# RWKV time mixing followed by a top-two mixture-of-experts layer

A Trainium2 kernel in Tile, and a series of changes to it. Each change is traced through the code, then its result is given.

The kernel walks blocks of `TB` = 512 tokens, with tiles sized for `D` = `F` = 256 and `E` = 8, so that the widest PSUM tiles fill one bank and `NPAIR` is 28. Pass `i` finishes block `i - 1` (`post`, `route`) and starts block `i` (`front`, `gates`, `recur`), so projections, scans and routing of two blocks overlap. `route` picks two experts per token and scatters each token's row into the DRAM tensor `rows`, in pages of 128 rows that belong to one expert pair. `page` loads one page, reads its expert pair from row 0, applies both experts and scatters the result into `out`, where `SKIP` in `TOK` exceeds the bounds check. Tile orders all engines through tile accesses, and `tc.manual_schedule` keeps the listed engines in code order.

## The inputs

The reference program's inputs, by name, type and shape:

~~~text
L0_attn_x: float32 [8, 2048, 256]
L0_attn_time_decay: float32 [256]
L0_attn_time_first: float32 [256]
L0_attn_time_mix_k: float32 [1, 1, 256]
L0_attn_time_mix_v: float32 [1, 1, 256]
L0_attn_time_mix_r: float32 [1, 1, 256]
L0_attn_Wk: float32 [256, 256]
L0_attn_Wv: float32 [256, 256]
L0_attn_Wr: float32 [256, 256]
L0_attn_Wo: float32 [256, 256]
L0_ffn_router_w: float32 [256, 8]
L0_ffn_w1: float32 [8, 256, 256]
L0_ffn_w2: float32 [8, 256, 256]
L0_ffn_shared_gate_up: float32 [256, 512]
L0_ffn_shared_down: float32 [256, 256]
L0_ffn_shared_gate_w: float32 [256, 1]
~~~

## The kernel

This version passes the check below.

~~~python
from contextlib import ExitStack
import concourse.bass as bass
import concourse.tile as tile
from concourse import mybir
from concourse.ap import dram_disjoint_views
from concourse.masks import make_identity
from concourse._compat import with_exitstack
F32 = mybir.dt.float32
F32R = mybir.dt.float32r
BF16 = mybir.dt.bfloat16
I32 = mybir.dt.int32
U32 = mybir.dt.uint32
AF = mybir.ActivationFunctionType
ALU = mybir.AluOpType
AX = mybir.AxisListType
PE = mybir.EngineType.PE
SP = mybir.EngineType.SP
ACT = mybir.EngineType.Activation
P = 128
EPS = 1e-5
FLOOR = -1.0e30
SKIP = 1 << 20
@with_exitstack
def tile_rwkv_then_moe(
    ctx: ExitStack,
    tc: tile.TileContext,
    x: bass.AP,
    time_decay: bass.AP,
    time_first: bass.AP,
    mix_k: bass.AP,
    mix_v: bass.AP,
    mix_r: bass.AP,
    Wk: bass.AP,
    Wv: bass.AP,
    Wr: bass.AP,
    Wo: bass.AP,
    router_w: bass.AP,
    w1: bass.AP,
    w2: bass.AP,
    shared_gate_up: bass.AP,
    shared_down: bass.AP,
    shared_gate_w: bass.AP,
    out: bass.AP,
):
    nc = tc.nc
    B, T, D = x.shape
    E, _, F = w1.shape
    TB = 512
    NT = TB // P
    KC = D // P
    FC = F // P
    NBS = T // TB
    NB = B * NBS
    NTOK = B * T
    NPAIR = E * (E - 1) // 2
    NPAGE = (NTOK - NPAIR) // P + NPAIR
    ROW = 2 * D + 8
    X1, SH, MEAN, RSTD, WLO, WHI, TOK, ELO, EHI = 0, D, 2 * D, 2 * D + 1, 2 * D + 2, 2 * D + 3, 2 * D + 4, 2 * D + 5, 2 * D + 6
    xf = x.flatten_outer_dims()
    of = out.flatten_outer_dims()
    rows = nc.dram_tensor("rows", ((NPAGE + 1) * P, ROW), F32).ap()
    rows_w = dram_disjoint_views(rows, 8)
    out_w = dram_disjoint_views(of, 8)
    const = ctx.enter_context(tc.tile_pool(name="const", bufs=1))
    wk_ = ctx.enter_context(tc.tile_pool(name="work", bufs=1))
    sm = ctx.enter_context(tc.tile_pool(name="small", bufs=2))
    pg = ctx.enter_context(tc.tile_pool(name="page", bufs=2))
    ps_a = ctx.enter_context(tc.tile_pool(name="ps_a", bufs=5, space=bass.MemoryType.PSUM))
    ps_b = ctx.enter_context(tc.tile_pool(name="ps_b", bufs=3, space=bass.MemoryType.PSUM))
    V, A, G = nc.vector, nc.scalar, nc.gpsimd
    xs = {}
    def load_x(i):
        xt = wk_.tile([P, NT, D], F32, tag="x_in", name=f"x_{i}", bufs=2)
        nc.sync.dma_start(xt, xf[i * TB : (i + 1) * TB, :].rearrange("(c p) d -> p c d", p=P))
        xs[i] = xt
    load_x(0)
    ident = const.tile([P, P], F32, tag="ident", name="ident")
    make_identity(nc, ident)
    nhalf = const.tile([P, NT], F32, tag="nhalf", name="nhalf")
    G.memset(nhalf, -0.5)
    def columns(src, name):
        t = const.tile([P, KC], F32, tag=name, name=name)
        G.dma_start(t, src.rearrange("(c p) -> p c", p=P))
        return t
    mixes = [columns(m.rearrange("a b d -> (a b d)"), n) for m, n in ((mix_k, "mk"), (mix_v, "mv"), (mix_r, "mr"))]
    u = columns(time_first, "u")
    w = columns(time_decay, "w")
    nw = const.tile([P, KC], F32, tag="nw", name="nw")
    V.tensor_scalar_min(w, w, 80.0)
    A.activation(w, w, AF.Exp)
    V.tensor_scalar_mul(nw, w, -1.0)
    def iota(shape, pattern, mult, base, name):
        i = const.tile(shape, I32, tag=name + "_i", name=name + "_i")
        G.iota(i, pattern=pattern, base=base, channel_multiplier=mult)
        return i
    tokens = iota([P, NTOK // P], [[P, NTOK // P]], 1, 0, "tokens")
    pair_i = iota([P, NPAIR], [[1, NPAIR]], 0, 1, "pair")
    pairs = const.tile([P, NPAIR], F32, tag="pairs", name="pairs")
    V.tensor_copy(pairs, pair_i)
    part_i = iota([P, 1], [[0, 1]], 1, 0, "part")
    part = const.tile([P, 1], F32, tag="part", name="part")
    V.tensor_copy(part, part_i)
    part128 = const.tile([P, 1], F32, tag="part128", name="part128")
    V.tensor_scalar_mul(part128, part, 128.0)
    ones_f = const.tile([P, P], F32, tag="ones_f", name="ones_f")
    G.memset(ones_f, 1.0)
    ones = const.tile([P, P], BF16, tag="ones", name="ones")
    G.memset(ones, 1.0)
    tri_f = const.tile([P, P], F32, tag="tri_f", name="tri_f")
    G.affine_select(tri_f, ones_f, pattern=[[1, P]], compare_op=ALU.is_gt, fill=0.0, base=0, channel_multiplier=-1)
    tri = const.tile([P, P], BF16, tag="tri", name="tri")
    V.tensor_copy(tri, tri_f)
    blank = const.tile([P, ROW], F32, tag="blank", name="blank")
    G.memset(blank, 0.0)
    G.memset(blank[:, TOK : TOK + 1].bitcast(I32), SKIP)
    cleared = 0
    def clear(upto):
        nonlocal cleared
        upto = min(upto, NPAGE + 1)
        n = upto - cleared
        if n > 0:
            nc.sync.dma_start(
                rows[cleared * P : upto * P, :].rearrange("(n p) d -> p n d", p=P),
                blank.unsqueeze(1).to_broadcast([P, n, ROW]),
            )
        cleared = upto
    def split(src, shape, name):
        hi = const.tile(shape, F32R, tag=name + "_hi", name=name + "_hi")
        lo = const.tile(shape, F32R, tag=name + "_lo", name=name + "_lo")
        A.copy(hi, src)
        V.tensor_tensor(lo, src, hi.bitcast(F32), ALU.subtract)
        return hi, lo
    def centered(t, chunks):
        s = sm.tile([P, len(chunks)], F32, tag="cs", name="cs")
        for n, c in enumerate(chunks):
            V.tensor_reduce(s[:, n : n + 1], c, AX.X, ALU.add)
        V.tensor_scalar_mul(s, s, 1.0 / D)
        for n, c in enumerate(chunks):
            V.tensor_scalar(c, c, s[:, n : n + 1], None, ALU.subtract)
    WT = []
    for n, W in (("WkT", Wk), ("WvT", Wv), ("WrT", Wr), ("WoT", Wo)):
        nat = wk_.tile([P, KC, D], F32, tag="xn", name=f"{n}_nat", bufs=2)
        nc.sync.dma_start(nat, W.rearrange("(c p) d -> p c d", p=P))
        wt = wk_.tile([P, KC, D], F32, tag="mix", name=f"{n}_t", bufs=2)
        pt = ps_a.tile([P, KC, D], F32, tag="a", name=f"{n}_ps")
        for dc in range(KC):
            for ec in range(KC):
                nc.tensor.transpose(pt[:, dc, ec * P : (ec + 1) * P], nat[:, ec, dc * P : (dc + 1) * P], ident)
        V.tensor_copy(wt, pt)
        if n == "WoT":
            centered(wt, [wt[:, c, :] for c in range(KC)])
        WT.append(split(wt, [P, KC, D], n))
    wr_f = const.tile([P, KC, E + 2], F32, tag="wr", name="wr")
    G.memset(wr_f, 0.0)
    G.dma_start(wr_f[:, :, 0:E], router_w.rearrange("(c p) e -> p c e", p=P))
    G.dma_start(wr_f[:, :, E : E + 1], shared_gate_w.rearrange("(c p) e -> p c e", p=P))
    wr = split(wr_f, [P, KC, E + 2], "wr")
    gu_f = wk_.tile([P, KC, 2 * F], F32, tag="mix", name="gu_f", bufs=2)
    nc.sync.dma_start(gu_f, shared_gate_up.rearrange("(c p) f -> p c f", p=P))
    wgu = split(gu_f, [P, KC, 2 * F], "wgu")
    dn_f = wk_.tile([P, FC, D], F32, tag="xn", name="dn_f", bufs=2)
    nc.sync.dma_start(dn_f, shared_down.rearrange("(c p) d -> p c d", p=P))
    centered(dn_f, [dn_f[:, c, :] for c in range(FC)])
    wdn = split(dn_f, [P, FC, D], "wdn")
    w1s = const.tile([P, E, KC, F], F32, tag="w1s", name="w1s")
    w2s = const.tile([P, E, FC, D], F32, tag="w2s", name="w2s")
    def load_experts():
        for e in range(E):
            nc.sync.dma_start(w1s[:, e], w1[e].rearrange("(c p) f -> p c f", p=P))
            nc.sync.dma_start(w2s[:, e], w2[e].rearrange("(c p) d -> p c d", p=P))
            centered(w2s, [w2s[:, e, c, :] for c in range(FC)])
    def small(shape, tag, name, dt=F32, bufs=None):
        return sm.tile(shape, dt, tag=tag, name=name, **({} if bufs is None else {"bufs": bufs}))
    def zero(shape, tag):
        t = small(shape, tag, tag + "_z")
        V.memset(t, 0.0)
        return t
    state = {}
    NP_ = [P, NPAIR]
    for n in ("R", "O", "F", "S"):
        state[n] = zero(NP_, n)
    state["opened"] = zero([P, 1], "opened0")
    state["filled"] = zero([P, 1], "filled0")
    state["q"] = zero([P, 1], "q")
    carried = {}
    def wide(tag, name, bufs=1, dt=F32):
        return wk_.tile([P, KC, TB], dt, tag=tag, name=name, bufs=bufs)
    def shifted(tag, i, first_value, bufs=1):
        if tag in carried and bufs == 1:
            t = carried[tag]
        else:
            t = wk_.tile([P, KC, TB + 1], F32, tag=tag, name=f"{tag}_{i}", bufs=bufs)
        if i % NBS == 0:
            V.memset(t[:, :, 0:1], first_value)
        else:
            V.tensor_copy(t[:, :, 0:1], carried[tag][:, :, TB : TB + 1])
        carried[tag] = t
        return t
    def inv_std(var, n, name):
        ve = small([P, NT], "ve", f"ve_{name}", bufs=4)
        rs = small([P, NT], "rs", f"rs_{name}", bufs=4)
        G.tensor_scalar(ve[:, :n], var, EPS, None, ALU.add)
        G.tensor_tensor(rs[:, :n], ve[:, :n], nhalf[:, :n], ALU.pow)
        return rs
    def moments(src, name):
        st = small([P, NT, 6], "st", f"st_{name}")
        mv = small([P, NT, 2], "mvar", f"mvar_{name}", bufs=3)
        for c in range(NT):
            V.bn_stats(st[:, c, :], src(c))
        for c in range(NT):
            V.bn_aggr(mv[:, c, :], st[:, c, :])
        return mv, inv_std(mv[:, :, 1], NT, name)
    def transposed(src, name):
        for kc in range(KC):
            pt = ps_a.tile([P, TB], F32, tag="a", name=f"tr_{name}_{kc}")
            for c in range(NT):
                nc.tensor.transpose(pt[:, c * P : (c + 1) * P], src[:, c, kc * P : (kc + 1) * P], ident)
            yield kc, pt
    def product(ps, pieces):
        todo = [(l[a], r[b]) for l, r in pieces for a, b in ((0, 0), (1, 0), (0, 1))]
        for n, (l, r) in enumerate(todo):
            nc.tensor.matmul(ps, l, r, start=(n == 0), stop=(n == len(todo) - 1))
    def cut(t, *idx):
        return tuple(h[idx] for h in t)
    ALL = slice(None)
    def project(W, src, oc, name):
        ps = ps_a.tile([P, TB], F32, tag="a", name=name)
        product(ps, [(cut(W, ALL, kc, slice(oc * P, (oc + 1) * P)), cut(src, ALL, kc, ALL)) for kc in range(KC)])
        return ps
    def to_tokens(src, W, name):
        for g in range(NT // 2):
            ps = ps_a.tile([P, 2, D], F32, tag="a", name=f"{name}_{g}")
            for s in range(2):
                c = 2 * g + s
                product(
                    ps[:, s, :],
                    [(cut(src, ALL, fc, slice(c * P, (c + 1) * P)), cut(W, ALL, fc, ALL)) for fc in range(FC)],
                )
            yield g, ps
    mid = {}
    def front(i):
        if i + 1 < NB:
            load_x(i + 1)
        xt = xs[i]
        mv, rs = moments(lambda c: xt[:, c, :], f"a{i}")
        xn = wk_.tile([P, NT, D], F32, tag="xn", name=f"xn_{i}", bufs=2)
        for c in range(NT):
            V.tensor_scalar(xn[:, c, :], xt[:, c, :], mv[:, c, 0:1], rs[:, c : c + 1], ALU.subtract, ALU.mult)
        xT = shifted("xT", i, 0.0, 2)
        for kc, pt in transposed(xn, f"a{i}"):
            A.copy(xT[:, kc, 1 : TB + 1], pt)
        last, cur = xT[:, :, 0:TB], xT[:, :, 1 : TB + 1]
        dx = wide("dx", f"dx_{i}")
        G.tensor_tensor(dx, cur, last, ALU.subtract)
        def mixed(n):
            t = wide("mix", f"mix{n}_{i}", bufs=2)
            for kc in range(KC):
                V.scalar_tensor_tensor(
                    t[:, kc, :], dx[:, kc, :], mixes[n][:, kc : kc + 1], last[:, kc, :], ALU.mult, ALU.add
                )
            hi = wide("mix_hi", f"mhi{n}_{i}", bufs=2, dt=F32R)
            lo = wide("mix_lo", f"mlo{n}_{i}", bufs=2, dt=F32R)
            A.copy(hi, t)
            G.tensor_tensor(lo, t, hi.bitcast(F32), ALU.subtract)
            return hi, lo
        m = mixed(0)
        pT = shifted("pT", i, FLOOR)
        d = wide("d", f"d_{i}")
        for kc in range(KC):
            k = project(WT[0], m, kc, f"k_{i}_{kc}")
            V.tensor_tensor_scan(
                pT[:, kc, 1 : TB + 1], nw[:, kc : kc + 1].to_broadcast([P, TB]), k, pT[:, kc, 0:1], ALU.add, ALU.max
            )
            V.tensor_tensor(d[:, kc, :], pT[:, kc, 0:TB], k, ALU.subtract)
        m = mixed(1)
        v = wide("v", f"v_{i}")
        for kc in range(KC):
            A.copy(v[:, kc, :], project(WT[1], m, kc, f"v_{i}_{kc}"))
        fa, fk, s = wide("fa", f"fa_{i}"), wide("fk", f"fk_{i}"), wide("s", f"s_{i}")
        for t, col, lim, op in ((fk, w, 0.0, ALU.max), (fa, w, 0.0, ALU.min), (s, u, 36.0, ALU.min)):
            for kc in range(KC):
                V.tensor_scalar(t[:, kc, :], d[:, kc, :], col[:, kc : kc + 1], lim, ALU.subtract, op)
        m = mixed(2)
        sr = wide("sr", f"sr_{i}")
        mid[i] = (v, fa, fk, s, m, sr)
    def gates(i):
        v, fa, fk, s, m, sr = mid[i]
        for kc in range(KC):
            A.activation(sr[:, kc, :], project(WT[2], m, kc, f"r_{i}_{kc}"), AF.Sigmoid)
    outs = {}
    def recur(i):
        v, fa, fk, s, m, sr = mid.pop(i)
        A.activation(fk, fk, AF.Exp, scale=-1.0)
        A.activation(fa, fa, AF.Exp)
        A.activation(s, s, AF.Exp)
        bT, aT = shifted("bT", i, 0.0), shifted("aT", i, 0.0)
        for kc in range(KC):
            V.tensor_tensor_scan(bT[:, kc, 1 : TB + 1], fa[:, kc, :], fk[:, kc, :], bT[:, kc, 0:1], ALU.mult, ALU.add)
        G.tensor_tensor(fk, fk, v, ALU.mult)
        den = wide("d", f"den_{i}")
        V.tensor_tensor(den, bT[:, :, 0:TB], s, ALU.mult)
        for kc in range(KC):
            V.tensor_tensor_scan(aT[:, kc, 1 : TB + 1], fa[:, kc, :], fk[:, kc, :], aT[:, kc, 0:1], ALU.mult, ALU.add)
        A.activation(den, den, AF.Ln, bias=1.0)
        V.tensor_tensor(s, aT[:, :, 0:TB], s, ALU.mult)
        A.activation(den, den, AF.Exp, scale=-1.0)
        G.tensor_tensor(s, s, v, ALU.add)
        G.tensor_tensor(sr, sr, den, ALU.mult)
        o = wide("mix", f"o_{i}", bufs=2)
        hi = wide("mix_hi", f"ohi_{i}", bufs=2, dt=F32R)
        lo = wide("mix_lo", f"olo_{i}", bufs=2, dt=F32R)
        V.tensor_tensor(o, s, sr, ALU.mult)
        A.copy(hi, o)
        V.tensor_tensor(lo, o, hi.bitcast(F32), ALU.subtract)
        outs[i] = (hi, lo)
    routed = {}
    def post(i):
        o = outs.pop(i)
        xt = xs.pop(i)
        row = wk_.tile([P, NT, ROW], F32, tag="row", name=f"row_{i}", bufs=2)
        ss = small([P, NT], "ss", f"ss_{i}")
        junk = wk_.tile([P, D], BF16, tag="junk", name=f"junk_{i}", bufs=1)
        for g, ps in to_tokens(o, WT[3], f"wo_{i}"):
            for q in range(2):
                c = 2 * g + q
                A.activation(junk, ps[:, q, :], AF.Square, scale=D**-0.5, accum_out=ss[:, c : c + 1])
            rs = inv_std(ss[:, 2 * g : 2 * g + 2], 2, f"b{i}_{g}")
            for q in range(2):
                c = 2 * g + q
                V.scalar_tensor_tensor(
                    row[:, c, X1 : X1 + D], ps[:, q, :], rs[:, q : q + 1], xt[:, c, :], ALU.mult, ALU.add
                )
        mv, rs = moments(lambda c: row[:, c, X1 : X1 + D], f"c{i}")
        xn = wk_.tile([P, NT, D], F32, tag="xn", name=f"xm_{i}", bufs=2)
        for c in range(NT):
            V.tensor_scalar(
                xn[:, c, :], row[:, c, X1 : X1 + D], mv[:, c, 0:1], rs[:, c : c + 1], ALU.subtract, ALU.mult
            )
        G.tensor_copy(row[:, :, MEAN : MEAN + 1], mv[:, :, 0:1])
        G.tensor_copy(row[:, :, RSTD], rs)
        x2 = (wide("x2_hi", f"x2h_{i}", dt=F32R), wide("x2_lo", f"x2l_{i}", dt=F32R))
        for kc, pt in transposed(xn, f"c{i}"):
            A.copy(x2[0][:, kc, :], pt)
            V.tensor_tensor(x2[1][:, kc, :], pt, x2[0].bitcast(F32)[:, kc, :], ALU.subtract)
        pl = ps_a.tile([P, NT, E + 2], F32, tag="a", name=f"lg_{i}")
        for c in range(NT):
            product(
                pl[:, c, :],
                [(cut(x2, ALL, kc, slice(c * P, (c + 1) * P)), cut(wr, ALL, kc, ALL)) for kc in range(KC)],
            )
        lg = small([P, NT, E + 2], "lg", f"lg_{i}")
        V.tensor_copy(lg, pl)
        h = wide("mix", f"h_{i}", bufs=2)
        hs = (wide("mix_hi", f"hhi_{i}", bufs=2, dt=F32R), wide("mix_lo", f"hlo_{i}", bufs=2, dt=F32R))
        for fc in range(FC):
            A.activation(h[:, fc, :], project(wgu, x2, fc, f"g_{i}_{fc}"), AF.Silu)
            V.tensor_tensor(h[:, fc, :], h[:, fc, :], project(wgu, x2, FC + fc, f"up_{i}_{fc}"), ALU.mult)
            A.copy(hs[0][:, fc, :], h[:, fc, :])
            G.tensor_tensor(hs[1][:, fc, :], h[:, fc, :], hs[0].bitcast(F32)[:, fc, :], ALU.subtract)
        routed[i] = (row, lg, hs)
    def route(i):
        row, lg, hs = routed.pop(i)
        clear(NPAIR + NT * (i + 1) if i + 1 < NB else NPAGE + 1)
        gate = small([P, NT, 1], "gate", f"gate_{i}")
        A.activation(gate, lg[:, :, E : E + 1], AF.Sigmoid)
        yield
        for g, ps in to_tokens(hs, wdn, f"sd_{i}"):
            for q in range(2):
                c = 2 * g + q
                A.activation(row[:, c, SH : SH + D], ps[:, q, :], AF.Copy, scale=gate[:, c, :])
        mx = small([P, NT, 8], "mx", f"mx_{i}")
        ix = small([P, NT, 8], "ix", f"ix_{i}", U32)
        for c in range(NT):
            V.max(mx[:, c, :], lg[:, c, 0:E])
        for c in range(NT):
            V.max_index(ix[:, c, :], mx[:, c, :], lg[:, c, 0:E])
        top = small([P, NT, 1], "top", f"top_{i}")
        V.tensor_copy(top, mx[:, :, 0:1])
        V.tensor_tensor(mx, mx, top.to_broadcast([P, NT, E]), ALU.subtract)
        A.activation(mx, mx, AF.Exp)
        tot = small([P, NT, 1], "tot", f"tot_{i}")
        V.tensor_reduce(tot, mx, AX.X, ALU.add)
        V.reciprocal(tot, tot)
        V.tensor_tensor(mx[:, :, 0:2], mx[:, :, 0:2], tot.to_broadcast([P, NT, 2]), ALU.mult)
        w0, w1_ = mx[:, :, 0:1], mx[:, :, 1:2]
        fi = small([P, NT, 2], "fi", f"fi_{i}")
        V.tensor_copy(fi, ix[:, :, 0:2])
        i0, i1 = fi[:, :, 0:1], fi[:, :, 1:2]
        pr = small([P, NT, 6], "pr", f"pr_{i}")
        lo, hi, sw, ta, tb, cd = (pr[:, :, n : n + 1] for n in range(6))
        V.tensor_tensor(lo, i0, i1, ALU.min)
        V.tensor_tensor(hi, i0, i1, ALU.max)
        V.tensor_tensor(sw, i0, i1, ALU.is_gt)
        V.scalar_tensor_tensor(ta, sw, 0.0, w0, ALU.is_equal, ALU.mult)
        V.tensor_tensor(tb, sw, w1_, ALU.mult)
        V.tensor_tensor(row[:, :, WLO : WLO + 1], ta, tb, ALU.add)
        V.scalar_tensor_tensor(ta, sw, 0.0, w1_, ALU.is_equal, ALU.mult)
        V.tensor_tensor(tb, sw, w0, ALU.mult)
        V.tensor_tensor(row[:, :, WHI : WHI + 1], ta, tb, ALU.add)
        V.tensor_copy(row[:, :, ELO : ELO + 1].bitcast(I32), lo)
        V.tensor_copy(row[:, :, EHI : EHI + 1].bitcast(I32), hi)
        V.tensor_copy(row[:, :, TOK].bitcast(I32), tokens[:, NT * i : NT * (i + 1)])
        V.memset(row[:, :, ROW - 1 : ROW], 0.0)
        V.scalar_tensor_tensor(cd, lo, float(2 * E - 3), lo, ALU.subtract, ALU.mult)
        V.scalar_tensor_tensor(cd, cd, -0.5, hi, ALU.mult, ALU.add)
        Z = small([P, NT + 1, NPAIR], "Z", f"Z_{i}", BF16)
        V.memset(Z[:, NT, :], 0.0)
        V.tensor_tensor(
            Z[:, 0:NT, :],
            cd.to_broadcast([P, NT, NPAIR]),
            pairs.unsqueeze(1).to_broadcast([P, NT, NPAIR]),
            ALU.is_equal,
        )
        pre = ps_a.tile([P, NT + 1, NPAIR], F32, tag="a", name=f"pre_{i}")
        nc.tensor.matmul(pre, tri, Z, start=True, stop=False)
        for j in range(1, NT + 1):
            nc.tensor.matmul(pre[:, j:, :], ones, Z[:, 0 : NT + 1 - j, :], start=False, stop=(j == NT))
        R, O, Fl, S = (state[n] for n in ("R", "O", "F", "S"))
        def mk(tag):
            return small(NP_, tag, f"{tag}_{i}")
        R1, O1, F1, S1 = mk("R"), mk("O"), mk("F"), mk("S")
        V.tensor_tensor(R1, R, pre[:, NT, :], ALU.add)
        oi = small(NP_, "oi", f"oi_{i}", I32)
        V.tensor_scalar(oi, R1, float(P - 1), None, ALU.add)
        V.tensor_scalar(oi, oi, -P, None, ALU.bitwise_and)
        V.tensor_copy(O1, oi)
        part_open = mk("ne")
        V.tensor_tensor(part_open, R1, O1, ALU.is_lt)
        V.scalar_tensor_tensor(F1, part_open, -float(P), O1, ALU.mult, ALU.add)
        nn, cs, dS, t1, t2 = mk("nn"), mk("cs"), mk("dS"), mk("t1"), mk("t2")
        onesn = ones_f[:, 0:NPAIR]
        V.tensor_tensor(nn, O1, O, ALU.subtract)
        V.tensor_tensor_scan(cs, onesn, nn, state["opened"][:, 0:1], ALU.mult, ALU.add)
        state["opened"] = cs[:, NPAIR - 1 : NPAIR]
        V.tensor_tensor(t1, cs, O1, ALU.subtract)
        V.tensor_tensor(dS, t1, S, ALU.subtract)
        V.scalar_tensor_tensor(t1, nn, 0.0, dS, ALU.is_gt, ALU.mult)
        V.tensor_tensor(S1, S, t1, ALU.add)
        V.tensor_tensor(t1, O, R, ALU.subtract)
        V.tensor_tensor(t2, R, S, ALU.add)
        def over(t):
            return t.unsqueeze(1).to_broadcast([P, NT, NPAIR])
        ge, vl = small([P, NT, NPAIR], "ge", f"ge_{i}"), small([P, NT, NPAIR], "vl", f"vl_{i}")
        V.tensor_tensor(ge, pre[:, 0:NT, :], over(t1), ALU.is_ge)
        V.tensor_tensor(ge, ge, over(dS), ALU.mult)
        V.tensor_tensor(vl, pre[:, 0:NT, :], over(t2), ALU.add)
        V.tensor_tensor(vl, vl, ge, ALU.add)
        V.tensor_tensor(vl, vl, Z[:, 0:NT, :], ALU.mult)
        slot = small([P, NT], "slot", f"slot_{i}")
        sloti = small([P, NT], "sloti", f"sloti_{i}", U32)
        V.tensor_reduce(slot, vl, AX.X, ALU.add)
        V.tensor_copy(sloti, slot)
        for c in range(NT):
            G.indirect_dma_start(
                out=rows_w[(NT * i + c) % len(rows_w)],
                out_offset=bass.IndirectOffsetOnAxis(ap=sloti[:, c : c + 1], axis=0),
                in_=row[:, c, :],
                in_offset=None,
                bounds_check=NPAGE * P - 1,
                oob_is_err=False,
            )
        M, cm, j, a = mk("M"), mk("cm"), mk("j"), mk("aa")
        V.tensor_tensor(M, F1, Fl, ALU.subtract)
        V.tensor_tensor_scan(cm, onesn, M, state["filled"][:, 0:1], ALU.mult, ALU.add)
        state["filled"] = cm[:, NPAIR - 1 : NPAIR]
        V.tensor_tensor(j, M, cm, ALU.subtract)
        V.tensor_scalar(j, j, part128[:, 0:1], None, ALU.add)
        V.tensor_tensor(a, Fl, j, ALU.add)
        V.tensor_tensor(t1, a, O, ALU.is_ge)
        V.tensor_tensor(t1, t1, dS, ALU.mult)
        V.tensor_tensor(a, a, S, ALU.add)
        V.tensor_tensor(a, a, t1, ALU.add)
        V.scalar_tensor_tensor(t1, M, P / 2.0, j, ALU.subtract, ALU.subtract)
        V.scalar_tensor_tensor(t2, j, P / 2.0, t1, ALU.add, ALU.mult)
        qc = small([P, 1], "qc", f"qc_{i}")
        V.scalar_tensor_tensor(t1, t2, 0.0, a, ALU.is_gt, ALU.mult, accum_out=qc)
        q1 = small([P, 1], "q", f"q_{i}")
        V.tensor_tensor(q1, state["q"], qc, ALU.add)
        qi = small([P, 1], "qi", f"qi_{i}", I32)
        V.tensor_copy(qi, q1)
        state.update(R=R1, O=O1, F=F1, S=S1, q=q1, qi=qi, open=part_open)
    def flush_list():
        Fl, S, po = (state[n] for n in ("F", "S", "open"))
        cs, t1, t2, a = (small(NP_, t, t + "_end") for t in ("cs", "t1", "t2", "aa"))
        V.tensor_scalar_mul(t1, po, float(P))
        V.tensor_tensor_scan(cs, ones_f[:, 0:NPAIR], t1, state["filled"][:, 0:1], ALU.mult, ALU.add)
        V.tensor_tensor(cs, cs, t1, ALU.subtract)
        V.tensor_tensor(a, Fl, S, ALU.add)
        V.tensor_tensor(a, a, po, ALU.mult)
        base = const.tile([P, 2], F32, tag="f_base", name="f_base")
        for g in range(2):
            at = base[:, g : g + 1]
            V.tensor_scalar(t2, cs, -float(P * P * g), part128[:, 0:1], ALU.add, ALU.is_equal)
            V.tensor_tensor(t1, t2, a, ALU.mult)
            V.tensor_reduce(at, t1, AX.X, ALU.add)
            none = small([P, 1], "qc", f"none_{g}")
            V.scalar_tensor_tensor(none, part128, float(P * P * g), state["opened"], ALU.add, ALU.is_ge)
            V.scalar_tensor_tensor(at, none, float(NPAGE * P), at, ALU.mult, ALU.add)
        V.tensor_tensor(base[:, 0:1], base[:, 0:1], state["q"], ALU.add)
        bi = const.tile([P, 2], I32, tag="f_bi", name="f_bi")
        V.tensor_copy(bi, base)
        return bi
    def page(n, at):
        row = pg.tile([P, ROW], F32, tag="prow", name=f"pr_{n}", bufs=3)
        at = nc.values_load(at, engines=[SP], min_val=0, max_val=NPAGE * P)
        nc.sync.dma_start(row, rows[bass.ds(at, P), :])
        xn = pg.tile([P, D], F32, tag="pxn", name=f"pxn_{n}", bufs=1)
        V.tensor_scalar(
            xn, row[:, X1 : X1 + D], row[:, MEAN : MEAN + 1], row[:, RSTD : RSTD + 1], ALU.subtract, ALU.mult
        )
        pt = ps_b.tile([P, KC, P], F32, tag="b", name=f"pt_{n}")
        for kc in range(KC):
            nc.tensor.transpose(pt[:, kc, :], xn[:, kc * P : (kc + 1) * P], ident)
        xT = pg.tile([P, KC, P], F32, tag="pxT", name=f"pxT_{n}", bufs=2)
        A.copy(xT, pt)
        ex = [
            nc.values_load(row[0:1, c : c + 1].bitcast(I32), engines=[PE], min_val=0, max_val=E - 1)
            for c in (ELO, EHI)
        ]
        ph = ps_b.tile([P, 2, F], F32, tag="b", name=f"ph_{n}")
        for s in range(2):
            for kc in range(KC):
                nc.tensor.matmul(
                    ph[:, s, :], xT[:, kc, :], w1s[:, bass.ds(ex[s], 1), kc, :], start=(kc == 0), stop=(kc == KC - 1)
                )
        h = pg.tile([P, 2, F], F32, tag="ph", name=f"h_{n}")
        A.activation(h, ph, AF.Silu)
        for s in range(2):
            V.tensor_scalar(h[:, s, :], h[:, s, :], row[:, WLO + s : WLO + s + 1], None, ALU.mult)
        pt = ps_b.tile([P, 2 * FC, P], F32, tag="b", name=f"pth_{n}")
        for s in range(2):
            for fc in range(FC):
                nc.tensor.transpose(pt[:, FC * s + fc, :], h[:, s, fc * P : (fc + 1) * P], ident)
        hT = pg.tile([P, 2 * FC, P], F32, tag="phT", name=f"hT_{n}")
        A.copy(hT, pt)
        py = ps_b.tile([P, D], F32, tag="b", name=f"py_{n}")
        for s in range(2):
            for fc in range(FC):
                nc.tensor.matmul(
                    py,
                    hT[:, FC * s + fc, :],
                    w2s[:, bass.ds(ex[s], 1), fc, :],
                    start=(s == 0 and fc == 0),
                    stop=(s == 1 and fc == FC - 1),
                )
        y = pg.tile([P, D], F32, tag="py", name=f"y_{n}", bufs=1)
        V.tensor_tensor(y, py, row[:, SH : SH + D], ALU.add)
        ss = small([P, 1], "pss", f"pss_{n}")
        junk = pg.tile([P, D], BF16, tag="pjunk", name=f"pj_{n}", bufs=1)
        A.activation(junk, y, AF.Square, scale=D**-0.5, accum_out=ss)
        rs = inv_std(ss, 1, f"p{n}")
        res = pg.tile([P, D], F32, tag="pres", name=f"res_{n}", bufs=2)
        V.scalar_tensor_tensor(res, y, rs[:, 0:1], row[:, X1 : X1 + D], ALU.mult, ALU.add)
        ti = small([P, 1], "pti", f"pti_{n}", U32, bufs=3)
        V.tensor_copy(ti, row[:, TOK : TOK + 1].bitcast(U32))
        G.indirect_dma_start(
            out=out_w[n % len(out_w)],
            out_offset=bass.IndirectOffsetOnAxis(ap=ti[:, 0:1], axis=0),
            in_=res,
            in_offset=None,
            bounds_check=NTOK - 1,
            oob_is_err=False,
        )
    done = 0
    for i in range(NB + 1):
        with tc.manual_schedule(engines={SP}):
            rt = iter(())
            if i > 0:
                post(i - 1)
            if i < NB:
                front(i)
            full = -((NPAIR * (P - 1) - TB * (i - 1)) // P) if i > 1 else 0
            while done < full:
                page(done, state["qi"][done : done + 1, 0:1])
                done += 1
            if i > 0:
                rt = route(i - 1)
                next(rt)
            if i < NB:
                gates(i)
                recur(i)
            for _ in rt:
                pass
        if i == 0:
            load_experts()
    with tc.manual_schedule(engines={SP}):
        slots = flush_list()
        for n in range(done, NPAGE):
            page(n, slots[n % P : n % P + 1, n // P : n // P + 1])
_INS = [
    "L0_attn_x",
    "L0_attn_time_decay",
    "L0_attn_time_first",
    "L0_attn_time_mix_k",
    "L0_attn_time_mix_v",
    "L0_attn_time_mix_r",
    "L0_attn_Wk",
    "L0_attn_Wv",
    "L0_attn_Wr",
    "L0_attn_Wo",
    "L0_ffn_router_w",
    "L0_ffn_w1",
    "L0_ffn_w2",
    "L0_ffn_shared_gate_up",
    "L0_ffn_shared_down",
    "L0_ffn_shared_gate_w",
]
def kernel(**inputs):
    import numpy as _np
    import concourse.bacc as _bacc
    import concourse.tile as _tile
    from concourse import mybir as _mybir
    from concourse.bass_utils import run_bass_kernel_spmd as _run
    nc = _bacc.Bacc("TRN2", target_bir_lowering=False, num_devices=1)
    arrays, args = {}, []
    for name in _INS:
        a = _np.ascontiguousarray(inputs[name])
        arrays[f"in_{name}_dram"] = a
        args.append(nc.dram_tensor(f"in_{name}_dram", a.shape, _mybir.dt.from_np(a.dtype), kind="ExternalInput").ap())
    shape = tuple(inputs["L0_attn_x"].shape)
    args.append(nc.dram_tensor("out_0_dram", shape, _mybir.dt.float32, kind="ExternalOutput").ap())
    with _tile.TileContext(nc) as tc:
        tile_rwkv_then_moe(tc, *args)
    r = _run(nc, [arrays], core_ids=[0])
    return r.results[0]["out_0_dram"]
~~~

## The check

Each version is built for the chip and then run in the instruction-level simulator with its race detector on. The run must end, and the outputs must be finite and agree with the reference within bounds. A version can fail by a data race (a PSUM bank conflict among them), a semaphore race, a deadlock, NaN or inf, wrong values, a read of memory that it has not written, or a refusal by the build. The simulator fills memory that was never written with NaN and refuses most reads of bytes that still belong to an earlier tile. Tile gives a tile its slot at its first write; tiles of one tag take their slots in the order in which the code first writes them, while other ready work may be reordered; a deadlock over slots is found when the kernel is built.

## Change 1, to the kernel above

~~~diff
--- before.py
+++ after.py
@@ -563,7 +563,7 @@
         )
     done = 0
     for i in range(NB + 1):
-        with tc.manual_schedule(engines={SP}):
+        with tc.manual_schedule(engines={ACT, SP}):
             rt = iter(())
             if i > 0:
                 post(i - 1)
@@ -583,7 +583,7 @@
                 pass
         if i == 0:
             load_experts()
-    with tc.manual_schedule(engines={SP}):
+    with tc.manual_schedule(engines={ACT, SP}):
         slots = flush_list()
         for n in range(done, NPAGE):
             page(n, slots[n % P : n % P + 1, n // P : n // P + 1])
~~~

The change adds `ACT` beside `SP` to the engines whose instructions `tc.manual_schedule` keeps in code order, in the main loop and around the final pages. Two things are to be checked: whether no `ACT` instruction waits on work that itself needs a later `ACT` or `SP` instruction, and whether the `mix_hi` and `mix_lo` slots suffice while `hs` stays live across `front` and `recur`.

In one pass `ACT` is given the work of `post(i - 1)`, the copies of `front(i)`, the pages, the `gate` sigmoid, `gates(i)`, `recur(i)` and the rest of `route`. Each operand comes from lines that run earlier in code order. Slot waits point backwards too: `load_x(i + 1)` takes one of two `x_in` slots after `post(i - 1)` has read the older tile. `v`, `fa`, `fk`, `s` and `sr`, one slot each, were last read in `recur(i - 1)`. In code order each `ps_a` tile is fully read before the next one is written, and there are five slots. So no `ACT` or `SP` instruction waits on a later one.

`hs` holds one of two `mix_hi` and one of two `mix_lo` slots from `post(i - 1)` until `to_tokens(hs, wdn, f"sd_{i}")`. The other slot is handed on: the `k` projections finish with `mixed(0)`, those for `v` with `mixed(1)`, and `gates(i)` with `mixed(2)`. Then `recur(i)` writes `ohi_i` and `olo_i` into it. Tile draws from the free slots, so two tiles are live against two slots. `route` frees `hs` before `post(i)` writes the next one.

Verdict: it passes the check.

Result: the version passed the check.

## Change 2, to the kernel above

This one passes the check and is taken as given; some later changes start from it.

~~~diff
--- before.py
+++ after.py
@@ -480,8 +480,8 @@
         V.tensor_copy(qi, q1)
         state.update(R=R1, O=O1, F=F1, S=S1, q=q1, qi=qi, open=part_open)
     def flush_list():
-        Fl, S, po = (state[n] for n in ("F", "S", "open"))
-        cs, t1, t2, a = (small(NP_, t, t + "_end") for t in ("cs", "t1", "t2", "aa"))
+        R, Fl, S, po = (state[n] for n in ("R", "F", "S", "open"))
+        cs, t1, t2, a, n = (small(NP_, t, t + "_end") for t in ("cs", "t1", "t2", "aa", "nn"))
         V.tensor_scalar_mul(t1, po, float(P))
         V.tensor_tensor_scan(cs, ones_f[:, 0:NPAIR], t1, state["filled"][:, 0:1], ALU.mult, ALU.add)
         V.tensor_tensor(cs, cs, t1, ALU.subtract)
~~~

## Change 3, on top of change 2

~~~diff
--- before.py
+++ after.py
@@ -360,7 +360,6 @@
         routed[i] = (row, lg, hs)
     def route(i):
         row, lg, hs = routed.pop(i)
-        clear(NPAIR + NT * (i + 1) if i + 1 < NB else NPAGE + 1)
         gate = small([P, NT, 1], "gate", f"gate_{i}")
         A.activation(gate, lg[:, :, E : E + 1], AF.Sigmoid)
         yield
~~~

The change removes the call to `clear` at the head of `route`, so `blank` is no longer copied into `rows`. Two things are to be checked: whether every row of `rows` that `page` loads has been written by a scatter in `route`, and whether rows without a token still carry `SKIP` in `TOK` and valid `ELO` and `EHI` values.

`rows` is a DRAM tensor that starts unwritten. With the call gone, its only writer is the scatter through `out=rows_w[(NT * i + c) % len(rows_w)]`, one row per token, `NTOK` rows in all. `page` runs `NPAGE` times and each load `rows[bass.ds(at, P), :]` takes 128 rows. With `NTOK` a multiple of 512, `NPAGE * P` is `NTOK` + 27 * 128, which is 3,456 rows more than were scattered.

In the main loop `full` admits only pages that must be full. After it, `flush_list` lists `Fl + S` for each pair with `part_open`, where `R1` is below `O1`. The rows of that page from `R1` on hold no token. `SP` loads pages in order of `n`, so the load of the first part-open page reads never-written rows, NaN, from `rows`.

`SKIP` existed only in `blank`, so those rows have no valid `TOK` either. `ELO` and `EHI` come from row 0, a token's row in a part-open page. The `none` entries at `NPAGE * P` have no written row at all, a second fault, met later because they stand at or past `opened`.

Verdict: it produces NaN or inf.

Result: the version produced NaN or inf.

~~~text
NonfiniteError: rows has 21840 nan elements, 32.8125%
~~~

## Change 4, on top of change 2

~~~diff
--- before.py
+++ after.py
@@ -58,7 +58,7 @@
     X1, SH, MEAN, RSTD, WLO, WHI, TOK, ELO, EHI = 0, D, 2 * D, 2 * D + 1, 2 * D + 2, 2 * D + 3, 2 * D + 4, 2 * D + 5, 2 * D + 6
     xf = x.flatten_outer_dims()
     of = out.flatten_outer_dims()
-    rows = nc.dram_tensor("rows", ((NPAGE + 1) * P, ROW), F32).ap()
+    rows = nc.dram_tensor("rows", (NPAGE * P, ROW), F32).ap()
     rows_w = dram_disjoint_views(rows, 8)
     out_w = dram_disjoint_views(of, 8)
     const = ctx.enter_context(tc.tile_pool(name="const", bufs=1))
@@ -110,20 +110,6 @@
     G.affine_select(tri_f, ones_f, pattern=[[1, P]], compare_op=ALU.is_gt, fill=0.0, base=0, channel_multiplier=-1)
     tri = const.tile([P, P], BF16, tag="tri", name="tri")
     V.tensor_copy(tri, tri_f)
-    blank = const.tile([P, ROW], F32, tag="blank", name="blank")
-    G.memset(blank, 0.0)
-    G.memset(blank[:, TOK : TOK + 1].bitcast(I32), SKIP)
-    cleared = 0
-    def clear(upto):
-        nonlocal cleared
-        upto = min(upto, NPAGE + 1)
-        n = upto - cleared
-        if n > 0:
-            nc.sync.dma_start(
-                rows[cleared * P : upto * P, :].rearrange("(n p) d -> p n d", p=P),
-                blank.unsqueeze(1).to_broadcast([P, n, ROW]),
-            )
-        cleared = upto
     def split(src, shape, name):
         hi = const.tile(shape, F32R, tag=name + "_hi", name=name + "_hi")
         lo = const.tile(shape, F32R, tag=name + "_lo", name=name + "_lo")
@@ -319,7 +305,7 @@
         xt = xs.pop(i)
         row = wk_.tile([P, NT, ROW], F32, tag="row", name=f"row_{i}", bufs=2)
         ss = small([P, NT], "ss", f"ss_{i}")
-        junk = wk_.tile([P, D], BF16, tag="junk", name=f"junk_{i}", bufs=1)
+        junk = wk_.tile([P, D], F32, tag="junk", name=f"junk_{i}", bufs=1)
         for g, ps in to_tokens(o, WT[3], f"wo_{i}"):
             for q in range(2):
                 c = 2 * g + q
@@ -360,7 +346,6 @@
         routed[i] = (row, lg, hs)
     def route(i):
         row, lg, hs = routed.pop(i)
-        clear(NPAIR + NT * (i + 1) if i + 1 < NB else NPAGE + 1)
         gate = small([P, NT, 1], "gate", f"gate_{i}")
         A.activation(gate, lg[:, :, E : E + 1], AF.Sigmoid)
         yield
@@ -486,24 +471,49 @@
         V.tensor_tensor_scan(cs, ones_f[:, 0:NPAIR], t1, state["filled"][:, 0:1], ALU.mult, ALU.add)
         V.tensor_tensor(cs, cs, t1, ALU.subtract)
         V.tensor_tensor(a, Fl, S, ALU.add)
-        V.tensor_tensor(a, a, po, ALU.mult)
+        V.tensor_tensor(n, R, Fl, ALU.subtract)
         base = const.tile([P, 2], F32, tag="f_base", name="f_base")
+        cnt = const.tile([P, 2], F32, tag="f_cnt", name="f_cnt")
         for g in range(2):
-            at = base[:, g : g + 1]
             V.tensor_scalar(t2, cs, -float(P * P * g), part128[:, 0:1], ALU.add, ALU.is_equal)
+            V.tensor_tensor(t2, t2, po, ALU.mult)
             V.tensor_tensor(t1, t2, a, ALU.mult)
-            V.tensor_reduce(at, t1, AX.X, ALU.add)
-            none = small([P, 1], "qc", f"none_{g}")
-            V.scalar_tensor_tensor(none, part128, float(P * P * g), state["opened"], ALU.add, ALU.is_ge)
-            V.scalar_tensor_tensor(at, none, float(NPAGE * P), at, ALU.mult, ALU.add)
+            V.tensor_reduce(base[:, g : g + 1], t1, AX.X, ALU.add)
+            V.tensor_tensor(t1, t2, n, ALU.mult)
+            V.tensor_reduce(cnt[:, g : g + 1], t1, AX.X, ALU.add)
         V.tensor_tensor(base[:, 0:1], base[:, 0:1], state["q"], ALU.add)
-        bi = const.tile([P, 2], I32, tag="f_bi", name="f_bi")
-        V.tensor_copy(bi, base)
-        return bi
-    def page(n, at):
+        full = small([P, 1], "qc", "full")
+        V.tensor_tensor(full, part128, state["filled"], ALU.is_lt)
+        V.scalar_tensor_tensor(cnt[:, 0:1], full, float(P), cnt[:, 0:1], ALU.mult, ALU.add)
+        slots = const.tile([P, 2 * P], I32, tag="f_slots", name="f_slots")
+        dg = wk_.tile([P, 2, 2, P], F32, tag="xn", name="f_dg", bufs=2)
+        for g in range(2):
+            V.tensor_scalar(dg[:, 0, g, :], ident, base[:, g : g + 1], None, ALU.mult)
+            V.tensor_scalar(dg[:, 1, g, :], ident, cnt[:, g : g + 1], None, ALU.mult)
+        ps = ps_a.tile([P, 2, 2 * P], F32, tag="a", name="f_ps")
+        nc.tensor.matmul(ps[:, 0, :], ones_f, dg[:, 0].rearrange("p g n -> p (g n)"), start=True, stop=True)
+        nc.tensor.matmul(ps[:, 1, :], ones_f, dg[:, 1].rearrange("p g n -> p (g n)"), start=True, stop=True)
+        ab = wk_.tile([P, 2, 2 * P], F32, tag="mix", name="f_ab", bufs=2)
+        V.tensor_scalar(ab[:, 1, :], ps[:, 1, :], part[:, 0:1], float(SKIP), ALU.is_le, ALU.mult)
+        V.scalar_tensor_tensor(ab[:, 0, :], ps[:, 0, :], part[:, 0:1], ab[:, 1, :], ALU.add, ALU.add)
+        V.tensor_copy(slots, ab[:, 0, :])
+        return slots
+    def page(n, slots=None):
         row = pg.tile([P, ROW], F32, tag="prow", name=f"pr_{n}", bufs=3)
-        at = nc.values_load(at, engines=[SP], min_val=0, max_val=NPAGE * P)
-        nc.sync.dma_start(row, rows[bass.ds(at, P), :])
+        if slots is None:
+            at = nc.values_load(state["qi"][n : n + 1, 0:1], engines=[SP], min_val=0, max_val=(NPAGE - 1) * P)
+            nc.sync.dma_start(row, rows[bass.ds(at, P), :])
+        else:
+            V.memset(row, 0.0)
+            V.memset(row[:, TOK : TOK + 1].bitcast(I32), SKIP)
+            G.indirect_dma_start(
+                out=row,
+                out_offset=None,
+                in_=rows,
+                in_offset=bass.IndirectOffsetOnAxis(ap=slots[:, n : n + 1].bitcast(U32), axis=0),
+                bounds_check=NPAGE * P - 1,
+                oob_is_err=False,
+            )
         xn = pg.tile([P, D], F32, tag="pxn", name=f"pxn_{n}", bufs=1)
         V.tensor_scalar(
             xn, row[:, X1 : X1 + D], row[:, MEAN : MEAN + 1], row[:, RSTD : RSTD + 1], ALU.subtract, ALU.mult
@@ -563,7 +573,7 @@
         )
     done = 0
     for i in range(NB + 1):
-        with tc.manual_schedule(engines={SP}):
+        with tc.manual_schedule(engines={ACT}):
             rt = iter(())
             if i > 0:
                 post(i - 1)
@@ -571,7 +581,7 @@
                 front(i)
             full = -((NPAIR * (P - 1) - TB * (i - 1)) // P) if i > 1 else 0
             while done < full:
-                page(done, state["qi"][done : done + 1, 0:1])
+                page(done)
                 done += 1
             if i > 0:
                 rt = route(i - 1)
@@ -583,10 +593,10 @@
                 pass
         if i == 0:
             load_experts()
-    with tc.manual_schedule(engines={SP}):
+    with tc.manual_schedule(engines={ACT}):
         slots = flush_list()
         for n in range(done, NPAGE):
-            page(n, slots[n % P : n % P + 1, n // P : n // P + 1])
+            page(n, slots)
 _INS = [
     "L0_attn_x",
     "L0_attn_time_decay",
~~~

The change drops `blank` and `clear`, gathers the final pages through per-row `slots` into preset rows, widens `junk` to F32, and fixes the order of `ACT` instead of `SP`. Two things are to be checked: whether `page` reads only scattered rows of `rows`, with unused `slots` entries beyond `bounds_check`, and whether `ACT` in code order never waits on a slot freed by its own later work.

`route` gives a pair's tokens the ordinals `R` to `R1 - 1` without a gap. In the loop, `full` is `TB * (i - 1)` routed tokens less 127 per pair, in pages, so each page loaded there has all 128 rows scattered. In `flush_list`, `cnt` is 128 below `filled`, `R` minus `Fl` for a part-open page and 0 for an unopened one. `ALU.is_le` against `part` adds `SKIP`, 1,048,576, to every row from `cnt` on. `bounds_check=NPAGE * P - 1` is at most 32,767 for the 256 columns of `slots`. Such rows keep the zeros and `SKIP` of the two `V.memset` lines, and zero bits name expert 0.

On `ACT`, `hs` keeps one of two `mix_hi` slots until `to_tokens` in `route`. The other passes through the three `mixed` tiles, and `gates(i)` frees it before `recur(i)` writes `ohi_i`. In `page`, the readers of `xT` and `hT` are matmuls that stand in the code before the next page's copies. `f_dg` and `f_ab` reuse `xn` and `mix` slots whose readers are all earlier. Every slot wait points to earlier code.

Verdict: it passes the check.

Result: the version passed the check.

## Change 5, on top of change 4

~~~diff
--- before.py
+++ after.py
@@ -305,7 +305,7 @@
         xt = xs.pop(i)
         row = wk_.tile([P, NT, ROW], F32, tag="row", name=f"row_{i}", bufs=2)
         ss = small([P, NT], "ss", f"ss_{i}")
-        junk = wk_.tile([P, D], F32, tag="junk", name=f"junk_{i}", bufs=1)
+        junk = wk_.tile([P, D], BF16, tag="junk", name=f"junk_{i}", bufs=1)
         for g, ps in to_tokens(o, WT[3], f"wo_{i}"):
             for q in range(2):
                 c = 2 * g + q
@@ -336,8 +336,8 @@
             )
         lg = small([P, NT, E + 2], "lg", f"lg_{i}")
         V.tensor_copy(lg, pl)
-        h = wide("mix", f"h_{i}", bufs=2)
-        hs = (wide("mix_hi", f"hhi_{i}", bufs=2, dt=F32R), wide("mix_lo", f"hlo_{i}", bufs=2, dt=F32R))
+        h = wide("h", f"h_{i}")
+        hs = (wide("h_hi", f"hhi_{i}", dt=F32R), wide("h_lo", f"hlo_{i}", dt=F32R))
         for fc in range(FC):
             A.activation(h[:, fc, :], project(wgu, x2, fc, f"g_{i}_{fc}"), AF.Silu)
             V.tensor_tensor(h[:, fc, :], h[:, fc, :], project(wgu, x2, FC + fc, f"up_{i}_{fc}"), ALU.mult)
@@ -486,7 +486,7 @@
         V.tensor_tensor(full, part128, state["filled"], ALU.is_lt)
         V.scalar_tensor_tensor(cnt[:, 0:1], full, float(P), cnt[:, 0:1], ALU.mult, ALU.add)
         slots = const.tile([P, 2 * P], I32, tag="f_slots", name="f_slots")
-        dg = wk_.tile([P, 2, 2, P], F32, tag="xn", name="f_dg", bufs=2)
+        dg = wk_.tile([P, 2, 2, P], F32, tag="f_dg", name="f_dg")
         for g in range(2):
             V.tensor_scalar(dg[:, 0, g, :], ident, base[:, g : g + 1], None, ALU.mult)
             V.tensor_scalar(dg[:, 1, g, :], ident, cnt[:, g : g + 1], None, ALU.mult)
~~~

The change makes `junk` BF16, moves `h` and `hs` to single-buffered tags `h`, `h_hi` and `h_lo`, and gives `dg` its own tag `f_dg`. Two things are to be checked: whether the added buffers fit within the SBUF left by the other pools, and whether each `h_hi` and `h_lo` tile is released by `to_tokens` in `route` before the next `post` must write it.

`wide` makes tiles of 2 * 512 * 4 = 4,096 bytes per partition. The new tags `h`, `h_hi` and `h_lo` add 12,288 bytes to `work`, and `f_dg`, `[P, 2, 2, P]` in F32, adds 2,048. The tags `mix`, `mix_hi`, `mix_lo` and `xn` keep both slots, since `mixed`, `recur`, `front` and `post` still use them. `junk` gives back only 512 bytes.

With each tile rounded up to a multiple of 32 bytes, `work` thus comes to 129,952 bytes, `const` to 65,440 besides `tokens_i`, and `small` to 8,704: 204,096 together. Of the 208 KiB (212,992 bytes) that the Trainium skill's SBUF page calls usable, at most 8,896 bytes remain. `page`, the last SBUF pool, needs 21,088: 6,240 for three `prow`, 4,096 each for `ph` and `phT`, 2,048 each for `pxT` and `pres`, 1,024 each for `pxn` and `py`, 512 for `pjunk`.

The single `h_hi` and `h_lo` slots are read by `to_tokens` in `route(i - 1)`, which ends before `post(i)` in the next pass writes them, so their release holds. The pool `page` has no place, and the kernel cannot be built.

Verdict: the build refuses it.

Result: the version was refused by the build.

~~~text
ValueError: Not enough space for pool "page" with 20.59375 kb per partition, max_allocated=0 in MemoryType.SB. There was 8.03125 kb per partition left
  Pool allocated at kernel.py:67
  line 633, in kernel: tile_rwkv_then_moe(tc, *args)
~~~
